# Loading and splitting the layer-1 weights earlier, with PE transposes, ACT copies and layer-1 bank waits rescheduled

A Trainium2 kernel in raw Bass, reviewed for correctness before it was run.

## The reference

~~~python
import numpy as np
import jax
import jax.numpy as jnp
def _softmax(x, axis=-1):
    return jax.nn.softmax(x, axis=axis)
def _gelu(x):
    return jax.nn.gelu(x, approximate=True)
def _silu(x):
    return jax.nn.silu(x)
def _sigmoid(x):
    return jax.nn.sigmoid(x)
def _layernorm(x, axis=-1, eps=1e-05):
    m = jnp.mean(x, axis=axis, keepdims=True)
    v = jnp.var(x, axis=axis, keepdims=True)
    return (x - m) / jnp.sqrt(v + eps)
def _scatter_add(tgt, idx, src, axis=0):
    return tgt.at[idx].add(src)
def _segment_sum(src, seg, n):
    return jax.ops.segment_sum(src, seg, n)
kernel_name = 'mk_dlrm_tower_d1_rec_r8_eaf02a'
def setup_inputs(seed: int=0):
    np.random.seed(seed)
    _w = jnp.asarray
    def _rec_inputs():
        import jax
        import jax.numpy as jnp
        _tk = jax.random.key(seed)
        ids = jnp.stack([jax.random.randint(jax.random.fold_in(_tk, 200 + f), (512,), 0, v, jnp.int32) for f, v in enumerate([125000, 1250, 1250, 12500, 1250, 12500, 12500, 1000, 1250, 1250, 12500, 1250, 12500, 12500, 1000, 12500, 1250, 1000, 1250, 1000, 1000, 12500, 1000, 1000, 1000, 1000])], axis=1)
        tbl_0 = 0.05 * jax.random.normal(jax.random.fold_in(_tk, 500 + 0), (125000, 128), jnp.float32)
        tbl_1 = 0.05 * jax.random.normal(jax.random.fold_in(_tk, 500 + 1), (1250, 128), jnp.float32)
        tbl_2 = 0.05 * jax.random.normal(jax.random.fold_in(_tk, 500 + 2), (1250, 128), jnp.float32)
        tbl_3 = 0.05 * jax.random.normal(jax.random.fold_in(_tk, 500 + 3), (12500, 128), jnp.float32)
        tbl_4 = 0.05 * jax.random.normal(jax.random.fold_in(_tk, 500 + 4), (1250, 128), jnp.float32)
        tbl_5 = 0.05 * jax.random.normal(jax.random.fold_in(_tk, 500 + 5), (12500, 128), jnp.float32)
        tbl_6 = 0.05 * jax.random.normal(jax.random.fold_in(_tk, 500 + 6), (12500, 128), jnp.float32)
        tbl_7 = 0.05 * jax.random.normal(jax.random.fold_in(_tk, 500 + 7), (1000, 128), jnp.float32)
        tbl_8 = 0.05 * jax.random.normal(jax.random.fold_in(_tk, 500 + 8), (1250, 128), jnp.float32)
        tbl_9 = 0.05 * jax.random.normal(jax.random.fold_in(_tk, 500 + 9), (1250, 128), jnp.float32)
        tbl_10 = 0.05 * jax.random.normal(jax.random.fold_in(_tk, 500 + 10), (12500, 128), jnp.float32)
        tbl_11 = 0.05 * jax.random.normal(jax.random.fold_in(_tk, 500 + 11), (1250, 128), jnp.float32)
        tbl_12 = 0.05 * jax.random.normal(jax.random.fold_in(_tk, 500 + 12), (12500, 128), jnp.float32)
        tbl_13 = 0.05 * jax.random.normal(jax.random.fold_in(_tk, 500 + 13), (12500, 128), jnp.float32)
        tbl_14 = 0.05 * jax.random.normal(jax.random.fold_in(_tk, 500 + 14), (1000, 128), jnp.float32)
        tbl_15 = 0.05 * jax.random.normal(jax.random.fold_in(_tk, 500 + 15), (12500, 128), jnp.float32)
        tbl_16 = 0.05 * jax.random.normal(jax.random.fold_in(_tk, 500 + 16), (1250, 128), jnp.float32)
        tbl_17 = 0.05 * jax.random.normal(jax.random.fold_in(_tk, 500 + 17), (1000, 128), jnp.float32)
        tbl_18 = 0.05 * jax.random.normal(jax.random.fold_in(_tk, 500 + 18), (1250, 128), jnp.float32)
        tbl_19 = 0.05 * jax.random.normal(jax.random.fold_in(_tk, 500 + 19), (1000, 128), jnp.float32)
        tbl_20 = 0.05 * jax.random.normal(jax.random.fold_in(_tk, 500 + 20), (1000, 128), jnp.float32)
        tbl_21 = 0.05 * jax.random.normal(jax.random.fold_in(_tk, 500 + 21), (12500, 128), jnp.float32)
        tbl_22 = 0.05 * jax.random.normal(jax.random.fold_in(_tk, 500 + 22), (1000, 128), jnp.float32)
        tbl_23 = 0.05 * jax.random.normal(jax.random.fold_in(_tk, 500 + 23), (1000, 128), jnp.float32)
        tbl_24 = 0.05 * jax.random.normal(jax.random.fold_in(_tk, 500 + 24), (1000, 128), jnp.float32)
        tbl_25 = 0.05 * jax.random.normal(jax.random.fold_in(_tk, 500 + 25), (1000, 128), jnp.float32)
        _rk = jax.random.fold_in(_tk, 7)
        r_dense_features = -0.000520686 + 1.00062 * jax.random.normal(jax.random.fold_in(_rk, 101), (512, 128), jnp.float32)
        W_top1 = 0.0405887 * jax.random.normal(jax.random.fold_in(_tk, 801), (607, 512), jnp.float32)
        W_top2 = 0.0441942 * jax.random.normal(jax.random.fold_in(_tk, 802), (512, 256), jnp.float32)
        W_top3 = 0.0625 * jax.random.normal(jax.random.fold_in(_tk, 803), (256, 1), jnp.float32)
        b_top1 = jnp.zeros((512,), jnp.float32)
        b_top2 = jnp.zeros((256,), jnp.float32)
        return (r_dense_features, ids, tbl_0, tbl_1, tbl_2, tbl_3, tbl_4, tbl_5, tbl_6, tbl_7, tbl_8, tbl_9, tbl_10, tbl_11, tbl_12, tbl_13, tbl_14, tbl_15, tbl_16, tbl_17, tbl_18, tbl_19, tbl_20, tbl_21, tbl_22, tbl_23, tbl_24, tbl_25, W_top1, b_top1, W_top2, b_top2, W_top3)
    r_dense_features, ids, tbl_0, tbl_1, tbl_2, tbl_3, tbl_4, tbl_5, tbl_6, tbl_7, tbl_8, tbl_9, tbl_10, tbl_11, tbl_12, tbl_13, tbl_14, tbl_15, tbl_16, tbl_17, tbl_18, tbl_19, tbl_20, tbl_21, tbl_22, tbl_23, tbl_24, tbl_25, W_top1, b_top1, W_top2, b_top2, W_top3 = _rec_inputs()
    def _L0_rec_setup():
        import jax, jax.numpy as jnp
        import numpy as np
        NUM_SPARSE = 26
        EMBED_DIM = 128
        BATCH = 2048
        key = jax.random.key(seed)
        k1, k2 = jax.random.split(key)
        dense_features = jax.random.normal(k1, (BATCH, EMBED_DIM), dtype=jnp.float32)
        sparse_features = jax.random.normal(k2, (BATCH, NUM_SPARSE, EMBED_DIM), dtype=jnp.float32)
        return {'dense_features': dense_features, 'sparse_features': sparse_features}
    _L0_rec_all = _L0_rec_setup()
    _L0_rec_in = {k: v for k, v in _L0_rec_all.items() if k in ()}
    del _L0_rec_all
    return {'r_dense_features': r_dense_features, 'ids': ids, 'tbl_0': tbl_0, 'tbl_1': tbl_1, 'tbl_2': tbl_2, 'tbl_3': tbl_3, 'tbl_4': tbl_4, 'tbl_5': tbl_5, 'tbl_6': tbl_6, 'tbl_7': tbl_7, 'tbl_8': tbl_8, 'tbl_9': tbl_9, 'tbl_10': tbl_10, 'tbl_11': tbl_11, 'tbl_12': tbl_12, 'tbl_13': tbl_13, 'tbl_14': tbl_14, 'tbl_15': tbl_15, 'tbl_16': tbl_16, 'tbl_17': tbl_17, 'tbl_18': tbl_18, 'tbl_19': tbl_19, 'tbl_20': tbl_20, 'tbl_21': tbl_21, 'tbl_22': tbl_22, 'tbl_23': tbl_23, 'tbl_24': tbl_24, 'tbl_25': tbl_25, 'W_top1': W_top1, 'b_top1': b_top1, 'W_top2': W_top2, 'b_top2': b_top2, 'W_top3': W_top3}
def reference(r_dense_features, ids, tbl_0, tbl_1, tbl_2, tbl_3, tbl_4, tbl_5, tbl_6, tbl_7, tbl_8, tbl_9, tbl_10, tbl_11, tbl_12, tbl_13, tbl_14, tbl_15, tbl_16, tbl_17, tbl_18, tbl_19, tbl_20, tbl_21, tbl_22, tbl_23, tbl_24, tbl_25, W_top1, b_top1, W_top2, b_top2, W_top3):
    import jax
    import jax.numpy as jnp
    def _L0_rec_ref(dense_features, sparse_features):
        import jax, jax.numpy as jnp
        import numpy as np
        NUM_SPARSE = 26
        EMBED_DIM = 128
        BATCH = 2048
        F = NUM_SPARSE + 1
        combined = jnp.concatenate([dense_features[:, None, :], sparse_features], axis=1)
        interactions = jnp.einsum('bfd,bgd->bfg', combined, combined)
        iu, ju = jnp.triu_indices(F, k=1)
        interactions_flat = interactions[:, iu, ju]
        return jnp.concatenate([dense_features, interactions_flat], axis=1)
    e = jnp.stack([tbl_0[ids[:, 0]], tbl_1[ids[:, 1]], tbl_2[ids[:, 2]], tbl_3[ids[:, 3]], tbl_4[ids[:, 4]], tbl_5[ids[:, 5]], tbl_6[ids[:, 6]], tbl_7[ids[:, 7]], tbl_8[ids[:, 8]], tbl_9[ids[:, 9]], tbl_10[ids[:, 10]], tbl_11[ids[:, 11]], tbl_12[ids[:, 12]], tbl_13[ids[:, 13]], tbl_14[ids[:, 14]], tbl_15[ids[:, 15]], tbl_16[ids[:, 16]], tbl_17[ids[:, 17]], tbl_18[ids[:, 18]], tbl_19[ids[:, 19]], tbl_20[ids[:, 20]], tbl_21[ids[:, 21]], tbl_22[ids[:, 22]], tbl_23[ids[:, 23]], tbl_24[ids[:, 24]], tbl_25[ids[:, 25]]], axis=1)
    z = _L0_rec_ref(r_dense_features, e)
    z = z.reshape(z.shape[0], -1)
    h = jnp.concatenate([z, r_dense_features], axis=1)
    h = jnp.maximum(h @ W_top1 + b_top1, 0.0)
    h = jnp.maximum(h @ W_top2 + b_top2, 0.0)
    y = h @ W_top3
    return y
_drawn_inputs = setup_inputs
def setup_inputs(seed=0):
    import zlib
    import numpy as np
    out = dict(_drawn_inputs(seed))
    spreads = {'b_top1': (0.0, 0.1), 'b_top2': (0.0, 0.1)}
    factors = {}
    for name, (base, spread) in spreads.items():
        noise = np.random.default_rng([zlib.crc32(name.encode()), seed]).standard_normal(out[name].shape)
        drawn = base * np.exp(spread * noise) if base else spread * noise
        out[name] = jnp.asarray(drawn.astype(out[name].dtype))
    for name, factor in factors.items():
        out[name] = (out[name] * factor).astype(out[name].dtype)
    return out
~~~

## The kernel before

This version passed the check below.

~~~python
import concourse.bass as bass
from concourse import mybir
from contextlib import ExitStack
BATCH = 512
D = 128
P = 128
ROWS = [125000, 1250, 1250, 12500, 1250, 12500, 12500, 1000, 1250, 1250, 12500, 1250, 12500,
        12500, 1000, 12500, 1250, 1000, 1250, 1000, 1000, 12500, 1000, 1000, 1000, 1000]
NUM_SPARSE = len(ROWS)
F = NUM_SPARSE + 1
H1, H2 = 512, 256
NT = BATCH // P
ONE_HOT = [7, 14, 17, 19, 20, 22, 23, 24]
GATHERED = [i for i in range(NUM_SPARSE) if i not in ONE_HOT]
ORDER = [0] + [i + 1 for i in ONE_HOT + GATHERED]
G0 = 1 + len(ONE_HOT)
KR = 125
C = ROWS[ONE_HOT[0]] // KR
GROUPS = [GATHERED[i:i + 4] for i in range(0, len(GATHERED), 4)]
NG = len(GATHERED)
AFTER_QUARTER = [[[0, 1], [2], [3, 4], []], [[0], [1], [2], [3]]]
Q = 32
SLOTS = 6
FOLDED = F - 1 - P // Q * SLOTS
G1 = 1 + FOLDED
NQ = 4
QS = P // NQ
PAIR = 2 * P
PARTS = SLOTS + 1
TABLE_RING = 3
SPLIT_RING = 3
OH_RING = 6
W1_ORDER = [SLOTS] + list(range(SLOTS))
ACT_CHUNKS = [[C - 1] if k % 2 == 0 else [3, C - 1] for k in range(len(ONE_HOT))]
def made_by_act(k, c):
    return sum(map(len, ACT_CHUNKS[:k])) + len([i for i in ACT_CHUNKS[k] if i < c])
def made_by_dve(k, c):
    return C * k + c - made_by_act(k, c)
def pair_rows():
    row = D
    for a in range(F):
        for b in range(a + 1, F):
            f, g = sorted((ORDER.index(a), ORDER.index(b)))
            if g < G1:
                yield F + f, g - 1, row
            else:
                yield Q * ((g - G1) // SLOTS) + f, (g - G1) % SLOTS, row
            row += 1
def dlrm_tower(nc, dense_t, idx_dram, oh_ids, tables, w1_dram, wd_dram, b1_dram, w2_dram, b2_dram, w3_dram, out):
    fp32 = mybir.dt.float32
    f32r = mybir.dt.float32r
    i32 = mybir.dt.int32
    ALU = mybir.AluOpType
    ACT = mybir.ActivationFunctionType
    ctx = ExitStack()
    with ctx:
        def sb(name, shape, dt=fp32):
            return ctx.enter_context(nc.sbuf_tensor(name, shape, dt))
        def sem(name):
            return ctx.enter_context(nc.semaphore(name))
        idx = sb("idx", [P, NT, NUM_SPARSE], i32)
        rows = sb("rows", [P, 2, NG, D])
        space = sb("space", [P, PARTS * H1])
        table = space[:, 0:TABLE_RING * C * D].rearrange("p (r n) -> p r n", r=TABLE_RING)
        w1 = space[:, :].rearrange("p (c n) -> p c n", c=PARTS)
        table_hi = sb("table_hi", [P, SPLIT_RING, C * D], f32r)
        table_lo = sb("table_lo", [P, SPLIT_RING, C * D], f32r)
        ids_all = sb("ids_all", [P, TABLE_RING, BATCH], i32)
        square = sb("square", [P, BATCH])
        one = sb("one", [P, 1])
        one_hot = sb("one_hot", [P, OH_RING, BATCH], f32r)
        row_no_i = sb("row_no_i", [P, C], i32)
        row_no = sb("row_no", [P, C])
        minus_row_no = sb("minus_row_no", [P, C])
        ident = sb("ident", [P, P])
        e_t = sb("e_t", [D, BATCH, Q])
        dense = sb("dense", [D, BATCH])
        dense_hi = sb("dense_hi", [D, BATCH], f32r)
        dense_lo = sb("dense_lo", [D, BATCH], f32r)
        z = sb("z", [P, SLOTS, P])
        z_hi = sb("z_hi", [P, SLOTS, PAIR], f32r)
        z_lo = sb("z_lo", [P, SLOTS, PAIR], f32r)
        w1_hi = sb("w1_hi", [P, PARTS, H1], f32r)
        w1_lo = sb("w1_lo", [P, PARTS, H1], f32r)
        w2 = sb("w2", [P, H1 // P, H2])
        w3 = sb("w3", [P, H2 // P])
        b1 = sb("b1", [P, H1 // P])
        b2 = sb("b2", [P, H2 // P])
        h1 = sb("h1", [P, H1 // P, PAIR])
        h2 = square[:, :].rearrange("p (m b) -> p m b", m=H2 // P)
        y = sb("y", [1, BATCH])
        ps = ctx.enter_context(nc.psum_tensor("ps", [P, 8 * 512], fp32))
        bank = ps[:, :].rearrange("p (k n) -> p k n", k=8)
        gram = ps[:, :].rearrange("p (k t n) -> p k t n", k=4, n=P)
        l1_bank = [4, 5, 0, 1]
        idx_in = sem("idx_in")
        dense_in = sem("dense_in")
        ids_in = [sem(f"ids_in{i}") for i in range(TABLE_RING)]
        table_in = [[sem(f"table_in{i}_{h}") for h in range(2)] for i in range(TABLE_RING)]
        w_in = sem("w_in")
        wd_in = sem("wd_in")
        w1_in = sem("w1_in")
        rows_in = [[sem(f"rows_in{t}_{q}") for q in range(len(GROUPS))] for t in range(NT)]
        cleared = sem("cleared")
        ident_ready = sem("ident_ready")
        iota_ready = sem("iota_ready")
        row_no_ready = sem("row_no_ready")
        pad_ready = sem("pad_ready")
        z_cleared = sem("z_cleared")
        copies_ready = sem("copies_ready")
        folded_act = sem("folded_act")
        folded_dve = sem("folded_dve")
        dense_ready = sem("dense_ready")
        dense_hi_ready = sem("dense_hi_ready")
        dense_lo_ready = sem("dense_lo_ready")
        w1_summed = sem("w1_summed")
        w1_hi_ready = sem("w1_hi_ready")
        w1_lo_ready = sem("w1_lo_ready")
        hi_ready = sem("hi_ready")
        lo_ready = sem("lo_ready")
        squared = sem("squared")
        one_hot_dve = sem("one_hot_dve")
        one_hot_act = sem("one_hot_act")
        one_hot_used = sem("one_hot_used")
        transposed = sem("transposed")
        table_kept = sem("table_kept")
        kept_act = sem("kept_act")
        kept_dve = sem("kept_dve")
        gram_done = sem("gram_done")
        z_act = sem("z_act")
        z_dve = sem("z_dve")
        z_hi_ready = sem("z_hi_ready")
        z_lo_ready = sem("z_lo_ready")
        h1_done = sem("h1_done")
        h1_act = sem("h1_act")
        h1_dve = sem("h1_dve")
        h2_done = sem("h2_done")
        h2_act = sem("h2_act")
        h2_dve = sem("h2_dve")
        y_done = sem("y_done")
        y_kept = sem("y_kept")
        stored = sem("stored")
        def half_cols(h):
            return slice(h * C // 2 * D, (h + 1) * C // 2 * D)
        def wait_groups(eng, n):
            eng.wait_ge(kept_act, (n + 1) // 2)
            if n >= 2:
                eng.wait_ge(kept_dve, n // 2)
        def group_places(t, q):
            f = G0 + 4 * q
            return e_t[:, t * P:(t + 1) * P, f:f + len(GROUPS[q])].rearrange("p b f -> p f b")
        def group_bank(t, q):
            k = q if t == 0 else 6 + (t * len(GROUPS) + q) % 2
            return bank[:, k, 0:P * len(GROUPS[q])].rearrange("p (f b) -> p f b", b=P)
        def take_interactions(copy, eng, folded, t, q, quadrants):
            i = NQ * t + q
            two_banks = gram[:, i % (2 * NQ) % 3, :, :]
            def take(s, j, rows, g0, n):
                b0 = QS * q + s
                return copy(z[Q * j:Q * j + rows, 0:n, b0:b0 + QS - 3:4].rearrange("p c t -> p t c"),
                            two_banks[Q * s:Q * s + rows, :, F * s + g0:F * s + g0 + n])
            for s in quadrants:
                take(s, 0, Q, 1, FOLDED).then_inc(folded, 1)
            for s in quadrants:
                for j in range(1, 4):
                    take(s, j, Q, G1 + SLOTS * j, SLOTS)
            if i == 0:
                eng.wait_ge(z_cleared, 1)
            eng.wait_ge(folded, len(quadrants) * (i + 1))
            for s in quadrants:
                last = take(s, 0, F, G1, SLOTS)
            return last
        def z_cols(t, q):
            b0 = QS * q
            return slice(b0, b0 + QS), slice(t % 2 * P + b0, t % 2 * P + b0 + QS)
        block = ctx.enter_context(nc.Block())
        @block.sync
        def _(sp):
            sp.dma_start(idx[:], idx_dram).then_inc(idx_in, 16)
            for k, f in enumerate(ONE_HOT):
                slot = k % TABLE_RING
                src = tables[f].rearrange("(p c) d -> p (c d)", p=KR)
                if k >= TABLE_RING:
                    sp.wait_ge(one_hot_dve, made_by_dve(k - TABLE_RING + 1, 0))
                    sp.wait_ge(one_hot_act, made_by_act(k - TABLE_RING + 1, 0))
                sp.dma_start(ids_all[:, slot, :], oh_ids[k:k + 1, :].partition_broadcast(P)).then_inc(ids_in[slot], 16)
                if k >= TABLE_RING:
                    sp.wait_ge(hi_ready, 2 * (k - TABLE_RING + 1))
                    sp.wait_ge(lo_ready, 2 * (k - TABLE_RING + 1))
                for h in range(2):
                    cols = half_cols(h)
                    sp.dma_start(table[0:112, slot, cols], src[0:112, cols]).then_inc(table_in[slot][h], 16)
                    sp.dma_start(table[112:KR, slot, cols], src[112:KR, cols]).then_inc(table_in[slot][h], 16)
                if k == 0:
                    sp.dma_start(dense[:], dense_t).then_inc(dense_in, 16)
            sp.dma_start(w2[:], w2_dram).then_inc(w_in, 16)
            sp.dma_start(w3[:], w3_dram).then_inc(w_in, 16)
            sp.dma_start(b1[:], b1_dram).then_inc(w_in, 16)
            sp.dma_start(b2[:], b2_dram).then_inc(w_in, 16)
            sp.dma_start(w1[:, SLOTS, :], wd_dram[0]).then_inc(wd_in, 16)
            sp.dma_start(h1[:, 0:2, :].rearrange("p n b -> p (n b)"), wd_dram[1]).then_inc(wd_in, 16)
            sp.wait_ge(hi_ready, 2 * len(ONE_HOT))
            sp.wait_ge(lo_ready, 2 * len(ONE_HOT))
            sp.dma_start(w1[:, 0:SLOTS, :], w1_dram).then_inc(w1_in, 16)
            sp.wait_ge(y_kept, NT // 2)
            sp.dma_start(out, y[:]).then_inc(stored, 16)
            sp.wait_ge(stored, 16)
        @block.gpsimd
        def _(pool):
            nc.gpsimd.iota(row_no_i[:], pattern=[[1, C]], base=0, channel_multiplier=C).then_inc(iota_ready, 1)
            nc.gpsimd.memset(ident[:], 0.0).then_inc(cleared, 1)
            pool.wait_ge(cleared, 1)
            nc.gpsimd.affine_select(out=ident[:], in_=ident[:], compare_op=ALU.not_equal, fill=1.0, base=0,
                                    pattern=[[-1, P]], channel_multiplier=1).then_inc(ident_ready, 1)
            pool.wait_ge(idx_in, 16)
            for t in range(NT):
                for n, f in enumerate(GATHERED):
                    if t >= 2 and n % 4 == 0:
                        pool.wait_ge(transposed, (t - 2) * len(GROUPS) + n // 4 + 1)
                    nc.gpsimd.indirect_dma_start(
                        out=rows[:, t % 2, n, :], out_offset=None, in_=tables[f],
                        in_offset=bass.IndirectOffsetOnAxis(ap=idx[:, t, f:f + 1], axis=0),
                    ).then_inc(rows_in[t][n // 4], 16)
        @block.vector
        def _(dve):
            nc.vector.memset(e_t[:, :, F + FOLDED:Q], 0.0).then_inc(pad_ready, 1)
            nc.vector.memset(z[0:Q, FOLDED:SLOTS, :], 0.0).then_inc(z_cleared, 1)
            dve.wait_ge(iota_ready, 1)
            nc.vector.tensor_copy(row_no[:], row_no_i[:]).then_inc(row_no_ready, 1)
            nc.vector.tensor_scalar(minus_row_no[:], row_no_i[:], -1.0, None, ALU.mult).then_inc(row_no_ready, 1)
            nc.vector.memset(one[:], 1.0).then_inc(row_no_ready, 1)
            dve.wait_ge(row_no_ready, 3)
            def table_rest(k, h):
                cols = half_cols(h)
                dve.wait_ge(hi_ready, 2 * k + h + 1)
                if k >= SPLIT_RING:
                    dve.wait_ge(one_hot_used, C * (k - SPLIT_RING + 1))
                nc.vector.tensor_tensor(table_lo[0:KR, k % SPLIT_RING, cols], table[0:KR, k % TABLE_RING, cols],
                                        table_hi[0:KR, k % SPLIT_RING, cols].bitcast(fp32), ALU.subtract
                                        ).then_inc(lo_ready, 1)
            for k in range(len(ONE_HOT)):
                for c in range(C):
                    if k == 0 and c == 2:
                        table_rest(0, 0)
                    if c == 3:
                        table_rest(k, 1)
                    if c == C - 1 and k + 1 < len(ONE_HOT):
                        table_rest(k + 1, 0)
                    if c in ACT_CHUNKS[k]:
                        continue
                    if c == 0:
                        dve.wait_ge(ids_in[k % TABLE_RING], 16 * (k // TABLE_RING + 1))
                    n = C * k + c
                    if n >= OH_RING:
                        dve.wait_ge(one_hot_used, n - OH_RING + 1)
                    nc.vector.tensor_scalar(one_hot[0:KR, n % OH_RING, :], ids_all[0:KR, k % TABLE_RING, :],
                                            row_no[0:KR, c:c + 1], None, ALU.is_equal).then_inc(one_hot_dve, 1)
            def keep_groups(t, qs):
                for q in qs:
                    n = t * len(GROUPS) + q
                    if n % 2:
                        dve.wait_ge(transposed, n + 1)
                        nc.vector.tensor_copy(group_places(t, q), group_bank(t, q)).then_inc(kept_dve, 1)
            def z_rest(i):
                cols, pair_cols = z_cols(i // NQ, i % NQ)
                dve.wait_ge(z_hi_ready, i + 1)
                nc.vector.tensor_tensor(z_lo[:, :, pair_cols], z[:, :, cols], z_hi[:, :, pair_cols].bitcast(fp32),
                                        ALU.subtract).then_inc(z_lo_ready, 1)
            keep_groups(0, range(len(GROUPS)))
            dve.wait_ge(dense_hi_ready, 1)
            nc.vector.tensor_tensor(dense_lo[:], dense[:], dense_hi[:].bitcast(fp32), ALU.subtract
                                    ).then_inc(dense_lo_ready, 1)
            dve.wait_ge(wd_in, 32)
            nc.vector.tensor_tensor(w1[:, SLOTS, :], w1[:, SLOTS, :], h1[:, 0:2, :].rearrange("p n b -> p (n b)"),
                                    ALU.add).then_inc(w1_summed, 1)
            for t in range(NT):
                for q in range(NQ):
                    i = NQ * t + q
                    dve.wait_ge(gram_done, i + 1)
                    if i >= NQ:
                        dve.wait_ge(z_hi_ready, i - NQ + 1)
                        dve.wait_ge(z_lo_ready, i - NQ + 1)
                    take_interactions(nc.vector.tensor_copy, dve, folded_dve, t, q, (0, 1)).then_inc(z_dve, 1)
                    if t < NT - 1:
                        keep_groups(t + 1, AFTER_QUARTER[t % 2][q])
                    if q or t % 2:
                        z_rest(i - 1)
                    if q == NQ - 1 and t % 2:
                        z_rest(i)
                    if i < PARTS:
                        c = W1_ORDER[i]
                        dve.wait_ge(w1_hi_ready, i + 1)
                        nc.vector.tensor_tensor(w1_lo[:, c, :], w1[:, c, :], w1_hi[:, c, :].bitcast(fp32),
                                                ALU.subtract).then_inc(w1_lo_ready, 1)
                if t % 2 == 0:
                    continue
                u = t // 2
                if u == 0:
                    dve.wait_ge(w_in, 16 * 4)
                for n in (1, 3):
                    dve.wait_ge(h1_done, 4 * u + n + 1)
                    nc.vector.tensor_scalar(h1[:, n, :], bank[:, l1_bank[n], 0:PAIR], b1[:, n:n + 1], 0.0,
                                            ALU.add, ALU.max).then_inc(h1_dve, 1)
                if t < NT - 1:
                    keep_groups(t + 1, range(4, len(GROUPS)))
                dve.wait_ge(h2_done, 2 * u + 2)
                nc.vector.tensor_scalar(h2[:, 1, :], bank[:, 3, 0:PAIR], b2[:, 1:2], 0.0, ALU.add, ALU.max
                                        ).then_inc(h2_dve, 1)
        @block.scalar
        def _(act):
            def keep_table(k):
                act.wait_ge(one_hot_used, C * (k + 1))
                nc.scalar.copy(e_t[:, :, 1 + k], bank[:, 6 + k % 2, :]).then_inc(table_kept, 1)
            def round_table(k, h):
                cols = half_cols(h)
                act.wait_ge(table_in[k % TABLE_RING][h], 32 * (k // TABLE_RING + 1))
                if k >= SPLIT_RING:
                    act.wait_ge(one_hot_used, C * (k - SPLIT_RING + 1))
                nc.scalar.copy(table_hi[0:KR, k % SPLIT_RING, cols], table[0:KR, k % TABLE_RING, cols]
                               ).then_inc(hi_ready, 1)
            def make_one_hot(k, c, half):
                made = made_by_act(k, c)
                if c == ACT_CHUNKS[k][0]:
                    act.wait_ge(ids_in[k % TABLE_RING], 16 * (k // TABLE_RING + 1))
                if made:
                    act.wait_ge(one_hot_act, made)
                nc.scalar.activation(square[0:KR, :], ids_all[0:KR, k % TABLE_RING, :], ACT.Square,
                                     bias=minus_row_no[0:KR, c:c + 1]).then_inc(squared, 1)
                if k + 1 < len(ONE_HOT):
                    for h in half:
                        round_table(k + 1, h)
                n = C * k + c
                if n >= OH_RING:
                    act.wait_ge(one_hot_used, n - OH_RING + 1)
                act.wait_ge(squared, made + 1)
                nc.scalar.activation(one_hot[0:KR, n % OH_RING, :], square[0:KR, :], ACT.Relu,
                                     bias=one[0:KR, :], scale=-2.0).then_inc(one_hot_act, 1)
            round_table(0, 0)
            round_table(0, 1)
            act.wait_ge(row_no_ready, 3)
            for k in range(len(ONE_HOT)):
                halves = [[0, 1]] if len(ACT_CHUNKS[k]) == 1 else [[0], [1]]
                for c, half in zip(ACT_CHUNKS[k], halves):
                    make_one_hot(k, c, half)
                if k >= 1:
                    keep_table(k - 1)
                if k == 2:
                    act.wait_ge(dense_in, 16)
                    nc.scalar.copy(e_t[:, :, 0], dense[:]).then_inc(dense_ready, 1)
                    nc.scalar.copy(e_t[:, :, F], dense[:]).then_inc(copies_ready, 1)
                if k == 4:
                    nc.scalar.copy(dense_hi[:], dense[:]).then_inc(dense_hi_ready, 1)
                    act.wait_ge(table_kept, 1)
                    nc.scalar.copy(e_t[:, :, F + 1], e_t[:, :, 1]).then_inc(copies_ready, 1)
            keep_table(len(ONE_HOT) - 1)
            def keep_groups(t, qs):
                for q in qs:
                    n = t * len(GROUPS) + q
                    if n % 2 == 0:
                        act.wait_ge(transposed, n + 1)
                        nc.scalar.copy(group_places(t, q), group_bank(t, q)).then_inc(kept_act, 1)
            keep_groups(0, range(len(GROUPS)))
            def round_weights(i):
                if i == 0:
                    act.wait_ge(w1_summed, 1)
                if i == 1:
                    act.wait_ge(w1_in, 16)
                c = W1_ORDER[i]
                nc.scalar.copy(w1_hi[:, c, :], w1[:, c, :]).then_inc(w1_hi_ready, 1)
            round_weights(0)
            for t in range(NT):
                for q in range(NQ):
                    i = NQ * t + q
                    act.wait_ge(gram_done, i + 1)
                    if i >= NQ:
                        act.wait_ge(z_hi_ready, i - NQ + 1)
                        act.wait_ge(z_lo_ready, i - NQ + 1)
                    take_interactions(nc.scalar.copy, act, folded_act, t, q, (2, 3)).then_inc(z_act, 1)
                    if t < NT - 1:
                        keep_groups(t + 1, AFTER_QUARTER[t % 2][q])
                    if i + 1 < PARTS:
                        round_weights(i + 1)
                    cols, pair_cols = z_cols(t, q)
                    act.wait_ge(z_act, i + 1)
                    act.wait_ge(z_dve, i + 1)
                    nc.scalar.copy(z_hi[:, :, pair_cols], z[:, :, cols]).then_inc(z_hi_ready, 1)
                if t % 2 == 0:
                    continue
                u = t // 2
                if u == 0:
                    act.wait_ge(w_in, 16 * 4)
                for n in (0, 2):
                    act.wait_ge(h1_done, 4 * u + n + 1)
                    nc.scalar.activation(h1[:, n, :], bank[:, l1_bank[n], 0:PAIR], ACT.Relu, bias=b1[:, n:n + 1]
                                         ).then_inc(h1_act, 1)
                if t < NT - 1:
                    keep_groups(t + 1, range(4, len(GROUPS)))
                act.wait_ge(h2_done, 2 * u + 1)
                nc.scalar.activation(h2[:, 0, :], bank[:, 2, 0:PAIR], ACT.Relu, bias=b2[:, 0:1]).then_inc(h2_act, 1)
                act.wait_ge(y_done, u + 1)
                nc.scalar.copy(y[:, u * PAIR:(u + 1) * PAIR], bank[0:1, 2, PAIR:2 * PAIR]).then_inc(y_kept, 1)
        @block.tensor
        def _(pe):
            def transpose_groups(t, qs):
                for q in qs:
                    n = t * len(GROUPS) + q
                    pe.wait_ge(rows_in[t][q], 16 * len(GROUPS[q]))
                    if t == 1 and q < 2:
                        pe.wait_ge(table_kept, len(ONE_HOT))
                    elif t:
                        wait_groups(pe, n - 1)
                    for i in range(len(GROUPS[q])):
                        last = nc.tensor.transpose(group_bank(t, q)[:, i, :], rows[:, t % 2, 4 * q + i, :], ident[:])
                    last.then_inc(transposed, 1)
            pe.wait_ge(ident_ready, 1)
            n = 0
            for k in range(len(ONE_HOT)):
                if k >= 2:
                    pe.wait_ge(table_kept, k - 1)
                for c in range(C):
                    if c in (0, C // 2):
                        pe.wait_ge(hi_ready, 2 * k + int(c > 0) + 1)
                        pe.wait_ge(lo_ready, 2 * k + int(c > 0) + 1)
                    if c in ACT_CHUNKS[k]:
                        pe.wait_ge(one_hot_act, made_by_act(k, c) + 1)
                    else:
                        pe.wait_ge(one_hot_dve, made_by_dve(k, c) + 1)
                    rows_c = slice(c * D, (c + 1) * D)
                    nc.tensor.matmul(bank[:, 6 + k % 2, :], table_hi[0:KR, k % SPLIT_RING, rows_c],
                                     one_hot[0:KR, n % OH_RING, :], start=c == 0, stop=False)
                    nc.tensor.matmul(bank[:, 6 + k % 2, :], table_lo[0:KR, k % SPLIT_RING, rows_c],
                                     one_hot[0:KR, n % OH_RING, :], start=False, stop=c == C - 1
                                     ).then_inc(one_hot_used, 1)
                    n += 1
                q = k - len(ONE_HOT) + len(GROUPS)
                if q >= 0:
                    transpose_groups(0, [q])
            for t in range(NT):
                u = t // 2
                wait_groups(pe, (t + 1) * len(GROUPS))
                if t == 0:
                    pe.wait_ge(pad_ready, 1)
                    pe.wait_ge(dense_ready, 1)
                    pe.wait_ge(copies_ready, FOLDED)
                for q in range(NQ):
                    i = t % 2 * NQ + q
                    if i >= 3:
                        pe.wait_ge(z_act, NQ * t + q - 2)
                        pe.wait_ge(z_dve, NQ * t + q - 2)
                    elif i == 1 and u:
                        pe.wait_ge(y_kept, u)
                    for g in range(QS // 4):
                        b0 = t * P + q * QS + 4 * g
                        last = nc.tensor.matmul(gram[:, i % 3, g, 0:4 * F],
                                                e_t[:, b0:b0 + 4, :].rearrange("p s f -> p (s f)"),
                                                e_t[:, b0:b0 + 4, 0:F], start=True, stop=True)
                    last.then_inc(gram_done, 1)
                    if t < NT - 1:
                        transpose_groups(t + 1, AFTER_QUARTER[t % 2][q])
                if t % 2 == 0:
                    continue
                cols = slice(u * PAIR, (u + 1) * PAIR)
                def layer1(n, weights, part, x, start=False, stop=False):
                    return nc.tensor.matmul(bank[:, l1_bank[n], 0:PAIR], weights[:, part, n * P:(n + 1) * P], x,
                                            start=start, stop=stop)
                if u == 0:
                    pe.wait_ge(dense_lo_ready, 1)
                    pe.wait_ge(w1_hi_ready, 1)
                    pe.wait_ge(w1_lo_ready, 1)
                pe.wait_ge(z_act, NQ * t + 3)
                pe.wait_ge(z_dve, NQ * t + 3)
                for n in range(H1 // P):
                    layer1(n, w1_hi, SLOTS, dense_hi[:, cols], start=True)
                    layer1(n, w1_hi, SLOTS, dense_lo[:, cols])
                    layer1(n, w1_lo, SLOTS, dense_hi[:, cols])
                if u == 0:
                    pe.wait_ge(w1_hi_ready, PARTS)
                    pe.wait_ge(w1_lo_ready, PARTS)
                pe.wait_ge(z_hi_ready, NQ * (t + 1))
                for n in range(H1 // P):
                    for c in range(SLOTS):
                        layer1(n, w1_hi, c, z_hi[:, c, :])
                        layer1(n, w1_lo, c, z_hi[:, c, :])
                    if n == 0:
                        pe.wait_ge(z_lo_ready, NQ * (t + 1))
                    for c in range(SLOTS):
                        last = layer1(n, w1_hi, c, z_lo[:, c, :], stop=c == SLOTS - 1)
                    last.then_inc(h1_done, 1)
                if t < NT - 1:
                    transpose_groups(t + 1, range(4, len(GROUPS)))
                for m in range(H2 // P):
                    for n in range(H1 // P):
                        if m == 0:
                            if n % 2 == 0:
                                pe.wait_ge(h1_act, 2 * u + n // 2 + 1)
                            else:
                                pe.wait_ge(h1_dve, 2 * u + n // 2 + 1)
                        last = nc.tensor.matmul(bank[:, 2 + m, 0:PAIR], w2[:, n, m * P:(m + 1) * P], h1[:, n, :],
                                                start=n == 0, stop=n == H1 // P - 1)
                    last.then_inc(h2_done, 1)
                y_row = bank[0:1, 2, PAIR:2 * PAIR]
                pe.wait_ge(h2_act, u + 1)
                nc.tensor.matmul(y_row, w3[:, 0:1], h2[:, 0, :], start=True, stop=False)
                pe.wait_ge(h2_dve, u + 1)
                nc.tensor.matmul(y_row, w3[:, 1:2], h2[:, 1, :], start=False, stop=True).then_inc(y_done, 1)
def kernel(**inputs):
    import numpy as np
    import concourse.bacc as bacc
    from concourse.bass_utils import run_bass_kernel_spmd
    ids = np.asarray(inputs["ids"])
    w1 = np.asarray(inputs["W_top1"])
    pairs = D + F * (F - 1) // 2
    w1_laid = np.zeros((P, SLOTS, H1), w1.dtype)
    for p, c, row in pair_rows():
        w1_laid[p, c] = w1[row]
    laid_out = {
        "dense_t": np.asarray(inputs["r_dense_features"]).T,
        "idx": ids.reshape(NT, P, NUM_SPARSE).transpose(1, 0, 2),
        "oh_ids": ids.T[ONE_HOT],
        "w1": w1_laid,
        "wd": np.stack([w1[0:D], w1[pairs:pairs + D]]),
        "b1": np.asarray(inputs["b_top1"]).reshape(H1 // P, P).T,
        "w2": np.asarray(inputs["W_top2"]).reshape(H1 // P, P, H2).transpose(1, 0, 2),
        "b2": np.asarray(inputs["b_top2"]).reshape(H2 // P, P).T,
        "w3": np.asarray(inputs["W_top3"]).reshape(H2 // P, P).T,
    }
    laid_out.update({f"tbl_{i}": inputs[f"tbl_{i}"] for i in range(NUM_SPARSE)})
    nc = bacc.Bacc("TRN2", target_bir_lowering=False, num_devices=1)
    arrays, dram = {}, {}
    for name, a in laid_out.items():
        a = np.ascontiguousarray(a)
        arrays[f"in_{name}"] = a
        dram[name] = nc.dram_tensor(f"in_{name}", a.shape, mybir.dt.from_np(a.dtype), kind="ExternalInput").ap()
    out = nc.dram_tensor("out_y", (1, BATCH), mybir.dt.float32, kind="ExternalOutput").ap()
    dlrm_tower(nc, dram["dense_t"], dram["idx"], dram["oh_ids"], [dram[f"tbl_{i}"] for i in range(NUM_SPARSE)],
               dram["w1"], dram["wd"], dram["b1"], dram["w2"], dram["b2"], dram["w3"], out)
    result = run_bass_kernel_spmd(nc, [arrays], core_ids=[0])
    return result.results[0]["out_y"].reshape(BATCH, 1)
~~~

## The change

The layer-1 weight buffer shares SBUF with the ring of one-hot tables. The change loads the two weight parts that lie over the ring slot freed first (`EARLY`) ahead of the other four (`LATE`), and rounds and splits them before the interaction loop. The first batch tile's transposes move ahead of each table's matmuls, and ACT evacuates them before the last table. Layer 1 may start on its first two PSUM banks one interaction quarter sooner.

~~~diff
--- before.py
+++ after.py
@@ -29,9 +29,11 @@
 PARTS = SLOTS + 1
 TABLE_RING = 3
 SPLIT_RING = 3
 OH_RING = 6
-W1_ORDER = [SLOTS] + list(range(SLOTS))
+EARLY = list(range(len(ONE_HOT) % TABLE_RING * C * D // H1, (len(ONE_HOT) % TABLE_RING + 1) * C * D // H1))
+LATE = [c for c in range(SLOTS) if c not in EARLY]
+W1_ORDER = [SLOTS] + EARLY + LATE
 ACT_CHUNKS = [[C - 1] if k % 2 == 0 else [3, C - 1] for k in range(len(ONE_HOT))]
 def made_by_act(k, c):
     return sum(map(len, ACT_CHUNKS[:k])) + len([i for i in ACT_CHUNKS[k] if i < c])
 def made_by_dve(k, c):
@@ -98,9 +100,10 @@
         ids_in = [sem(f"ids_in{i}") for i in range(TABLE_RING)]
         table_in = [[sem(f"table_in{i}_{h}") for h in range(2)] for i in range(TABLE_RING)]
         w_in = sem("w_in")
         wd_in = sem("wd_in")
-        w1_in = sem("w1_in")
+        w1_early = sem("w1_early")
+        w1_late = sem("w1_late")
         rows_in = [[sem(f"rows_in{t}_{q}") for q in range(len(GROUPS))] for t in range(NT)]
         cleared = sem("cleared")
         ident_ready = sem("ident_ready")
         iota_ready = sem("iota_ready")
@@ -198,11 +201,12 @@
             sp.dma_start(b1[:], b1_dram).then_inc(w_in, 16)
             sp.dma_start(b2[:], b2_dram).then_inc(w_in, 16)
             sp.dma_start(w1[:, SLOTS, :], wd_dram[0]).then_inc(wd_in, 16)
             sp.dma_start(h1[:, 0:2, :].rearrange("p n b -> p (n b)"), wd_dram[1]).then_inc(wd_in, 16)
+            sp.dma_start(w1[:, EARLY[0]:EARLY[-1] + 1, :], w1_dram[:, EARLY[0]:EARLY[-1] + 1, :]).then_inc(w1_early, 16)
             sp.wait_ge(hi_ready, 2 * len(ONE_HOT))
             sp.wait_ge(lo_ready, 2 * len(ONE_HOT))
-            sp.dma_start(w1[:, 0:SLOTS, :], w1_dram).then_inc(w1_in, 16)
+            sp.dma_start(w1[:, LATE[0]:LATE[-1] + 1, :], w1_dram[:, LATE[0]:LATE[-1] + 1, :]).then_inc(w1_late, 16)
             sp.wait_ge(y_kept, NT // 2)
             sp.dma_start(out, y[:]).then_inc(stored, 16)
             sp.wait_ge(stored, 16)
         @block.gpsimd
@@ -272,8 +276,15 @@
                                     ).then_inc(dense_lo_ready, 1)
             dve.wait_ge(wd_in, 32)
             nc.vector.tensor_tensor(w1[:, SLOTS, :], w1[:, SLOTS, :], h1[:, 0:2, :].rearrange("p n b -> p (n b)"),
                                     ALU.add).then_inc(w1_summed, 1)
+            def weights_rest(i):
+                c = W1_ORDER[i]
+                dve.wait_ge(w1_hi_ready, i + 1)
+                nc.vector.tensor_tensor(w1_lo[:, c, :], w1[:, c, :], w1_hi[:, c, :].bitcast(fp32),
+                                        ALU.subtract).then_inc(w1_lo_ready, 1)
+            for i in range(1 + len(EARLY)):
+                weights_rest(i)
             for t in range(NT):
                 for q in range(NQ):
                     i = NQ * t + q
                     dve.wait_ge(gram_done, i + 1)
@@ -286,13 +297,10 @@
                     if q or t % 2:
                         z_rest(i - 1)
                     if q == NQ - 1 and t % 2:
                         z_rest(i)
-                    if i < PARTS:
-                        c = W1_ORDER[i]
-                        dve.wait_ge(w1_hi_ready, i + 1)
-                        nc.vector.tensor_tensor(w1_lo[:, c, :], w1[:, c, :], w1_hi[:, c, :].bitcast(fp32),
-                                                ALU.subtract).then_inc(w1_lo_ready, 1)
+                    if 1 <= i < PARTS - len(EARLY):
+                        weights_rest(i + len(EARLY))
                 if t % 2 == 0:
                     continue
                 u = t // 2
                 if u == 0:
@@ -351,24 +359,27 @@
                 if k == 4:
                     nc.scalar.copy(dense_hi[:], dense[:]).then_inc(dense_hi_ready, 1)
                     act.wait_ge(table_kept, 1)
                     nc.scalar.copy(e_t[:, :, F + 1], e_t[:, :, 1]).then_inc(copies_ready, 1)
-            keep_table(len(ONE_HOT) - 1)
             def keep_groups(t, qs):
                 for q in qs:
                     n = t * len(GROUPS) + q
                     if n % 2 == 0:
                         act.wait_ge(transposed, n + 1)
                         nc.scalar.copy(group_places(t, q), group_bank(t, q)).then_inc(kept_act, 1)
             keep_groups(0, range(len(GROUPS)))
+            keep_table(len(ONE_HOT) - 1)
             def round_weights(i):
                 if i == 0:
                     act.wait_ge(w1_summed, 1)
                 if i == 1:
-                    act.wait_ge(w1_in, 16)
+                    act.wait_ge(w1_early, 16)
+                if i == 1 + len(EARLY):
+                    act.wait_ge(w1_late, 16)
                 c = W1_ORDER[i]
                 nc.scalar.copy(w1_hi[:, c, :], w1[:, c, :]).then_inc(w1_hi_ready, 1)
-            round_weights(0)
+            for i in range(1 + len(EARLY)):
+                round_weights(i)
             for t in range(NT):
                 for q in range(NQ):
                     i = NQ * t + q
                     act.wait_ge(gram_done, i + 1)
@@ -377,10 +388,10 @@
                         act.wait_ge(z_lo_ready, i - NQ + 1)
                     take_interactions(nc.scalar.copy, act, folded_act, t, q, (2, 3)).then_inc(z_act, 1)
                     if t < NT - 1:
                         keep_groups(t + 1, AFTER_QUARTER[t % 2][q])
-                    if i + 1 < PARTS:
-                        round_weights(i + 1)
+                    if i + 1 + len(EARLY) < PARTS:
+                        round_weights(i + 1 + len(EARLY))
                     cols, pair_cols = z_cols(t, q)
                     act.wait_ge(z_act, i + 1)
                     act.wait_ge(z_dve, i + 1)
                     nc.scalar.copy(z_hi[:, :, pair_cols], z[:, :, cols]).then_inc(z_hi_ready, 1)
@@ -414,8 +425,11 @@
                     last.then_inc(transposed, 1)
             pe.wait_ge(ident_ready, 1)
             n = 0
             for k in range(len(ONE_HOT)):
+                q = k - len(ONE_HOT) + len(GROUPS)
+                if q >= 0:
+                    transpose_groups(0, [q])
                 if k >= 2:
                     pe.wait_ge(table_kept, k - 1)
                 for c in range(C):
                     if c in (0, C // 2):
@@ -431,11 +445,8 @@
                     nc.tensor.matmul(bank[:, 6 + k % 2, :], table_lo[0:KR, k % SPLIT_RING, rows_c],
                                      one_hot[0:KR, n % OH_RING, :], start=False, stop=c == C - 1
                                      ).then_inc(one_hot_used, 1)
                     n += 1
-                q = k - len(ONE_HOT) + len(GROUPS)
-                if q >= 0:
-                    transpose_groups(0, [q])
             for t in range(NT):
                 u = t // 2
                 wait_groups(pe, (t + 1) * len(GROUPS))
                 if t == 0:
@@ -466,11 +477,12 @@
                 if u == 0:
                     pe.wait_ge(dense_lo_ready, 1)
                     pe.wait_ge(w1_hi_ready, 1)
                     pe.wait_ge(w1_lo_ready, 1)
-                pe.wait_ge(z_act, NQ * t + 3)
-                pe.wait_ge(z_dve, NQ * t + 3)
                 for n in range(H1 // P):
+                    if n % 2 == 0:
+                        pe.wait_ge(z_act, NQ * t + 2 + n // 2)
+                        pe.wait_ge(z_dve, NQ * t + 2 + n // 2)
                     layer1(n, w1_hi, SLOTS, dense_hi[:, cols], start=True)
                     layer1(n, w1_hi, SLOTS, dense_lo[:, cols])
                     layer1(n, w1_lo, SLOTS, dense_hi[:, cols])
                 if u == 0:
~~~

## The check

The check is the build for the chip, then a run in the instruction-level simulator with its race detector on. The run must end, and the outputs must be finite and agree with the reference within bounds. The ways it can end:

A. it passes
B. a data race: two accesses to the same memory (SBUF, PSUM or DRAM) that nothing orders, a PSUM bank conflict among them
C. a semaphore race: a wait that different increments can meet, or an increment or clear that is not ordered with a wait and can change what the wait sees
D. deadlock or hang: instructions wait on each other for ever, whether the build finds the cycle, the simulator stops, or the run times out
E. NaN or inf turns up in an output or on the way
F. wrong values: finite, but they differ from the reference by more than the check allows
G. a read of memory that was never written or still holds another tile's data, or an access out of bounds
H. the build refuses the kernel: no space, an operand or instruction that the hardware rules do not allow, or a check of the builder such as low-precision accumulation
I. the chip stops the program with an error

## The review, before the run

**Geometry.** `C` = 8, so a table slot is 1024 columns, or two weight parts. `len(ONE_HOT) % TABLE_RING` = 2, giving `EARLY` = [4, 5], `LATE` = [0..3] and `W1_ORDER` = [6, 4, 5, 0, 1, 2, 3]. Parts 4 and 5 are columns 2048–3071 of `space`, exactly ring slot 2. That slot last holds table 5.

**Early weight DMA against table 5 (least trusted).** The write to `w1[:, EARLY[0]:EARLY[-1] + 1, :]` follows the SP loop with no wait of its own. SP's newest knowledge comes from trip k = 7:
- `hi_ready` and `lo_ready` ≥ 2·(7−3+1) = 10, which covers tables 0–4 only.
- `one_hot_act` ≥ `made_by_act(5, 0)` = 7. The seventh increment is the Relu of (4, 7). ACT issues `round_table(5, 0)` and `round_table(5, 1)` before that Relu, so ACT's reads of table 5 are covered.
- `one_hot_dve` ≥ 40 − 7 = 33, which is chunk (4, 6).

On DVE, `table_rest(5, 0)` comes at k = 4, c = 7, just after increment 33. `table_rest(5, 1)` comes at k = 5, c = 3. They are `lo_ready` increments 11 and 12, and both read `table[0:KR, 2, cols]`.

The w2, w3, bias and wd DMAs in between add no wait. The ACT and PE chains behind `one_hot_act` = 7 reach only matmul (4, 1), so they do not imply these reads either. The DMA write and the two DVE reads are therefore unordered. A wait for `lo_ready` ≥ 12 (with `hi_ready` ≥ 12 for clarity) is missing. Queue delay may let the reads win in time, but that is not an ordering.

**Last table against the first gram.** `keep_table(7)` writes `e_t[:, :, 8]`. It used to precede `keep_groups(0, ...)` on ACT, so PE's `wait_groups(pe, 5)` (`kept_act` ≥ 3) implied it. Now it follows. At t = 0 PE also waits for `pad_ready`, `dense_ready` and `copies_ready`, none of which covers it. The table loop waits for `table_kept` up to 6. The wait for 8 sits in `transpose_groups(1, ...)`, after the first quarter's matmuls.

The first gram reads all 32 columns of `e_t[:, b0:b0+4, :]`, so it reads column 8 unordered. It may read bytes never written, which are NaN in the simulator. This is a second race, later in time.

**Checked and safe.**
- Late DMA: it waits for `hi_ready` and `lo_ready` ≥ 16, so all eight tables are consumed.
- Weight splits: ACT rounds indices 0–2 before the loop and 3–6 at i = 0..3. DVE splits 0–2 before the loop and 3–6 at i = 1..4. Each count reaches `PARTS` = 7 once.
- `w1_early` and `w1_late` each get one DMA and one wait of 16. ACT waits at indices 1 and 3, matching the parts' order.
- Layer 1 banks: `l1_bank` = [4, 5, 0, 1]. Banks 4/5 last hold quarter 5 of the pair, so `NQ*t + 2` suffices. Banks 0/1 hold quarter 6, so `NQ*t + 3` suffices.
- Transposes at t = 0 go to banks 0–4 and table matmuls to banks 6/7. Groups 0–4 run at k = 3–7, each once.
- Deadlock: the t = 0 gathers need only `idx_in`. All five transposes precede table 7's matmuls, so ACT's `transposed` ≥ 5 is reachable. DVE raises `w1_summed` before waiting for rounded weights.
- Transposes for t = 1, q < 2 still wait for `table_kept` = 8 before reusing banks 6/7.
- Shapes, dtypes and numerics are unchanged. SBUF does not grow, and there is one more semaphore.

The slot-2 conflict comes first in the run, during the one-hot phase.

Chances: A 3%, B 87%, C 1%, D 1%, E 3%, F 2%, G 2%, H 1%, I 0%.

Forecast: B

## The result

The version read memory that it had not written, or went out of bounds.

~~~text
RuntimeError: Attempt to read data for sbuf tensor e_t (id: 19) accessed memory that's partially uninitialized
~~~

## The repair

A later version passed the same check. Against the failing version:

~~~diff
--- before.py
+++ after.py
@@ -202,6 +202,8 @@
             sp.dma_start(b2[:], b2_dram).then_inc(w_in, 16)
             sp.dma_start(w1[:, SLOTS, :], wd_dram[0]).then_inc(wd_in, 16)
             sp.dma_start(h1[:, 0:2, :].rearrange("p n b -> p (n b)"), wd_dram[1]).then_inc(wd_in, 16)
+            sp.wait_ge(hi_ready, 2 * (len(ONE_HOT) - 2))
+            sp.wait_ge(lo_ready, 2 * (len(ONE_HOT) - 2))
             sp.dma_start(w1[:, EARLY[0]:EARLY[-1] + 1, :], w1_dram[:, EARLY[0]:EARLY[-1] + 1, :]).then_inc(w1_early, 16)
             sp.wait_ge(hi_ready, 2 * len(ONE_HOT))
             sp.wait_ge(lo_ready, 2 * len(ONE_HOT))
@@ -416,9 +418,7 @@
                 for q in qs:
                     n = t * len(GROUPS) + q
                     pe.wait_ge(rows_in[t][q], 16 * len(GROUPS[q]))
-                    if t == 1 and q < 2:
-                        pe.wait_ge(table_kept, len(ONE_HOT))
-                    elif t:
+                    if n >= len(GROUPS) + 2:
                         wait_groups(pe, n - 1)
                     for i in range(len(GROUPS[q])):
                         last = nc.tensor.transpose(group_bank(t, q)[:, i, :], rows[:, t % 2, 4 * q + i, :], ident[:])
@@ -453,6 +453,7 @@
                     pe.wait_ge(pad_ready, 1)
                     pe.wait_ge(dense_ready, 1)
                     pe.wait_ge(copies_ready, FOLDED)
+                    pe.wait_ge(table_kept, len(ONE_HOT))
                 for q in range(NQ):
                     i = t % 2 * NQ + q
                     if i >= 3:
~~~

## Which parts matter

Each of these was run through the same check:

- only the part of the repair at lines 205 to 205 (from `sp.dma_start(w1[:, EARLY[0]:EARLY[-1] + 1, :], w1_dram[:, EARLY[0]:EAR`) of the failing version: read memory that it had not written, or went out of bounds, as before
- only the part of the repair at lines 419 to 421 (from `if t == 1 and q < 2:`) of the failing version: read memory that it had not written, or went out of bounds, as before
- only the part of the repair at lines 456 to 456 (from `for q in range(NQ):`) of the failing version: failed with a data race ("RaceCondition: Single-core race (core 0) / WRITE(space) without proper synchronization with prior op READ(space) which is DVE instruction #49, but this WRITE is only synchronized with DVE instructions through #48. The current op is SDMA packets on HWDGE queue of SP (qSPDynamicHW) engines 0,1,2,3,4,5,6,7,8,9,10,11,12,13,14,15 (#48 on engine 0). / Prior Instruction I-462 : DVE TensorTensor wait:S[one_hot_used]>=24 out=[dt.float32r@table_lo_set+2048:[[3072, 125], [1, 512]]] in=[dt.float32@space_set+2048:[[3584, 125], [1, 512]], dt.float32@table_hi_set+2048:")
- the repair without its part at lines 205 to 205 (from `sp.dma_start(w1[:, EARLY[0]:EARLY[-1] + 1, :], w1_dram[:, EARLY[0]:EAR`) of the failing version: failed with a data race ("RaceCondition: Single-core race (core 0) / WRITE(space) without proper synchronization with prior op READ(space) which is DVE instruction #49, but this WRITE is only synchronized with DVE instructions through #48. The current op is SDMA packets on HWDGE queue of SP (qSPDynamicHW) engines 0,1,2,3,4,5,6,7,8,9,10,11,12,13,14,15 (#48 on engine 0). / Prior Instruction I-462 : DVE TensorTensor wait:S[one_hot_used]>=24 out=[dt.float32r@table_lo_set+2048:[[3072, 125], [1, 512]]] in=[dt.float32@space_set+2048:[[3584, 125], [1, 512]], dt.float32@table_hi_set+2048:")
- the repair without its part at lines 419 to 421 (from `if t == 1 and q < 2:`) of the failing version: passed the check
- the repair without its part at lines 456 to 456 (from `for q in range(NQ):`) of the failing version: read memory that it had not written, or went out of bounds, as before

## Why

**The fault that gave the message.** `keep_table(7)` is the only writer of column 8 of `e_t`: `nc.scalar.copy(e_t[:, :, 1 + k], bank[:, 6 + k % 2, :])`. The change moved `keep_table(len(ONE_HOT) - 1)` on ACT from before `keep_groups(0, range(len(GROUPS)))` to after it.

PE guards the first interaction matmul with `wait_groups(pe, (t + 1) * len(GROUPS))`. At t = 0 that is n = 5, so `kept_act` ≥ 3 and `kept_dve` ≥ 2. In the old order the third `kept_act` increment followed the table copy on ACT, so it covered column 8 as well. In the new order it comes before that copy.

The other t = 0 waits do not cover it. `pad_ready` is for columns 29–31, `dense_ready` for column 0, and `copies_ready` for columns 27 and 28. The table loop waits for `table_kept` only up to 6. The wait for 8 is in `transpose_groups(1, ...)`, which PE reaches after the first quarter's matmuls.

`keep_table(7)` also starts late: it waits for `one_hot_used` ≥ 64, which PE raises with its last table matmul, just ahead of the interaction matmuls. PE then reads `e_t[:, b0:b0 + 4, :]`, all 32 columns. Column 8 has no earlier writer, so the access is "partially uninitialized". Which matmul raised the error is not shown.

**A second fault, hidden behind the first.** The early weight DMA overwrites ring slot 2 while table 5 may still be read there. SP's last relevant knowledge is `hi_ready` and `lo_ready` ≥ 10 and `one_hot_dve` ≥ 33.

Counting DVE instructions from 1 gives five set-up instructions, ten `table_rest` calls and 33 one-hots. Number 48 is therefore the one-hot of chunk (4, 6), and number 49 is `table_rest(5, 0)`. The race text says the write is synchronised "through #48" and the prior read is #49. Its `one_hot_used` ≥ 24 is 8·(5−3+1), and its offset 2048 is slot 2, half 0.

**The repair.**
- `pe.wait_ge(table_kept, len(ONE_HOT))` at t = 0 cures the reported fault, since it orders the read after the write. Alone, it changes the result to the race on `space`. The repair without it still reads unwritten memory.
- The two SP waits, `2 * (len(ONE_HOT) - 2)` = 12 on `hi_ready` and `lo_ready`, cure the race. Count 12 on `lo_ready` is `table_rest(5, 1)`, the last DVE read of table 5. They have no part in the reported message: alone they leave it as it was. Without them the race fails the check.
- The edit in `transpose_groups` has nothing to do with either fault. The repair passes without it. It drops a `table_kept` wait at n = 5 and 6 that the new wait already makes redundant.

**Not settled.** With both faults present, the runs show the unwritten read reported and the race not. Whether that is because the read came earlier, or because races are reported later, is not shown. Whether `lo_ready` alone would do on SP is not run.

## On a chip

Yes, it can do harm. By the code, nothing makes PE wait for ACT's copy into column 8 before the first quarter's interaction matmuls, so those matmuls can multiply whatever bytes lie there and give wrong interactions with no error. The Trainium skill, in "Trainium Architecture — The Big Picture", says that engines run in parallel, synchronise only through semaphores, and that unsynchronised access to the same memory is a real hazard; how often the copy would lose on a chip is not shown.

## The review in hindsight

The review found both faults. It named the cause of the reported failure in its paragraph on the last table and the first gram, down to column 8 and the lost cover of `kept_act` ≥ 3. It still chose B.

The step that went wrong is resting the forecast on "The slot-2 conflict comes first in the run, during the one-hot phase." It assumed that the fault which comes earlier in the run is the one reported. No line of the code says that the slot-2 conflict is the earlier one.

The review also treated the gram read only as a possibility: "It may read bytes never written". The code made that far more likely than it allowed. `keep_table(7)` cannot start before `one_hot_used` reaches 64, which comes from PE's last table matmul, and the interaction matmuls follow closely. Column 8 has no other writer, so an early read meets unwritten bytes, and the message shows that the simulator refuses such a read. For the DMA the review conceded that queue delay might let the reads win. A fault likely to happen in fact deserved more than the 2% given to G.

The slot-2 argument itself was right to the instruction: the race run names synchronisation through DVE #48 and a read at #49, as its counts imply.

## What to carry to other kernels

When a producer is moved later on its engine, find every consumer that relied on a later semaphore of that engine to cover it, and check that some wait still covers the producer in its new place. When a load is moved earlier into shared space, count the last reads that its existing waits really cover. If two orderings are missing, ask which one lets a read meet bytes with no earlier writer: here that one was reported and the race was not, and each needed its own wait.
